# A change to a kernel

A Trainium2 kernel in Tile for eight cores. Each change is traced through the code before it is run; then its result is given, and at the end why.

## The inputs

From the reference program:

~~~python
kernel_name = 'mk_decoder_postln_d1_seqx_r8_6c7853'
~~~

The reference program's inputs, by name, type and shape, before any split over the cores:

~~~text
x: bfloat16 [32, 64, 256]
ctx_512: bfloat16 [32, 64, 64]
L0_attn_Wq: bfloat16 [256, 256]
L0_attn_bq: bfloat16 [256]
L0_attn_Wk: bfloat16 [256, 256]
L0_attn_bk: bfloat16 [256]
L0_attn_Wv: bfloat16 [256, 256]
L0_attn_bv: bfloat16 [256]
L0_attn_Wo: bfloat16 [256, 256]
L0_attn_bo: bfloat16 [256]
L0_attn_alibi_slopes: bfloat16 [16]
L0_ffn_gate_w: bfloat16 [64, 256]
L0_ffn_w_gate_up: bfloat16 [64, 352, 256]
L0_ffn_w_down: bfloat16 [64, 256, 176]
L0_ffn_ws_gate_up: bfloat16 [704, 256]
L0_ffn_ws_down: bfloat16 [256, 352]
~~~

## The kernel

This version passes the check below.

~~~python
import numpy as np
import concourse.bass as bass
from concourse import mybir
from concourse.kernels.custom_comms import mesh
BF = mybir.dt.bfloat16
F16 = mybir.dt.float16
F32 = mybir.dt.float32
ALU = mybir.AluOpType
AF = mybir.ActivationFunctionType
AX = mybir.AxisListType
C = 64
NEG = -30000.0
def input_shard_spec():
    ax = ("core_a", "core_b", "hbm")
    return {
        "x": (ax, None, None),
        "ctx_512": (ax, None, None),
        "L0_ffn_w_gate_up": (ax, None, None),
        "L0_ffn_w_down": (ax, None, None),
    }
def bc(ap, axis, n):
    u = ap.unsqueeze(axis)
    shape = list(u.shape)
    shape[axis] = n
    return u.broadcast_to(shape)
def np_bf16(a):
    import ml_dtypes
    return np.asarray(a, dtype=np.float32).astype(ml_dtypes.bfloat16)
def kernel(tc, ins, outs):
    nc = tc.nc
    G = [list(range(8))]
    V, S, PL, PE = nc.vector, nc.scalar, nc.gpsimd, nc.tensor
    p = np.arange(128)
    ident_np = np.eye(128)
    tri_np = (p[:, None] < p[None, :]).astype(np.float32)
    causal_np = np.where((p[:, None] % 64) >= np.arange(64)[None, :], 0.0, NEG).astype(np.float16)
    kmask_np = (p[:, None] // 8 % 4 == np.arange(4)[None, :]).astype(np.float32)
    words = np.concatenate([
        np_bf16(ident_np).view(np.uint16), np_bf16(tri_np).view(np.uint16),
        causal_np.view(np.uint16), kmask_np.view(np.uint16).reshape(128, 8)], 1)
    import ml_dtypes
    ctab = nc.inline_tensor(np.ascontiguousarray(words).view(ml_dtypes.bfloat16), name="ctab")
    aug = np.zeros((3, 2, 4, 4, 32), np.float32)
    aug[2, 0, :, :, 17] = 1.0
    aug[1, 1, :, :, 16] = 1.0
    pos = np.tile(np.arange(64), 4)
    posr_np = np.stack([np.ones(256), pos, -pos])
    rtab = nc.inline_tensor(np_bf16(np.concatenate([aug.reshape(3, 1024), posr_np], 1)), name="rtab")
    sel_np = (np.arange(64)[:, None, None] % 32 == np.arange(8)[None, :, None]) * np.ones((64, 8, 64))
    stab = nc.inline_tensor(np_bf16(sel_np.reshape(64, 512)), name="stab")
    with tc.sbuf_pool(name="sb", bufs=1) as sb, tc.sbuf_pool(name="wk", bufs=2) as wk, \
            tc.psum_pool(name="ps", bufs=6) as ps, tc.psum_pool(name="pa", bufs=1) as pa:
        def T(shape, dt, name, tag=None):
            return sb.tile(shape, dt, name=name, tag=tag or name)
        def PS(shape, dt, name):
            return ps.tile(shape, dt, name=name, tag="ps")
        def zero(eng, ap):
            eng.memset(ap, 0.0)
        xflat = ins["x"][:].rearrange("b s d -> (b s) d")
        dum = T([128, 8], F32, "dum")
        augt = T([128, 2, 4, 128], BF, "augt")
        posr = T([128, 256], BF, "posr")
        WqP = T([128, 2, 2, 512], BF, "WqP", tag="QT")
        V.memset(augt[:].rearrange("p a g c -> p (a g c)").bitcast(F32), 0.0)
        V.memset(posr[:].bitcast(F32), 0.0)
        V.memset(dum[:], 0.0)
        S.activation(dum[:, 0:1], dum[:, 1:2], AF.Tanh)
        x_tm = T([128, 2, 256], BF, "x_tm")
        nc.scalar.dma_start(out=x_tm[:], in_=xflat.rearrange("(t p) d -> p t d", p=128))
        WT = {n: T([128, 2, 256], BF, n + "T") for n in ("Wq", "Wk", "Wv", "Wo")}
        for n in ("Wq", "Wk", "Wv", "Wo"):
            nc.sync.dma_start_transpose(out=WT[n][:], in_=ins["L0_attn_" + n][:, :])
        ct = T([128, 328], BF, "ct")
        nc.scalar.dma_start(out=ct[:], in_=ctab[:, :])
        ident, tri = ct[:, 0:128], ct[:, 128:256]
        cmt = ct[:, 256:320].bitcast(F16)
        cft = ct[:, 320:328].bitcast(F32)
        nc.scalar.dma_start(out=augt[0:3].rearrange("p a g c -> p (a g c)"), in_=rtab[:, 0:1024])
        nc.scalar.dma_start(out=posr[0:3], in_=rtab[:, 1024:1280])
        bia = T([1, 5, 256], BF, "bia")
        for i, n in enumerate(("bq", "bk", "bv", "bo")):
            PL.dma_start(out=bia[:, i, :], in_=ins["L0_attn_" + n][:].rearrange("(o c) -> o c", o=1))
        PL.dma_start(out=bia[:, 4, 0:16], in_=ins["L0_attn_alibi_slopes"][:].rearrange("(o h) -> o h", o=1))
        ctx_dup = T([128, 4, 64], BF, "ctx_dup")
        cb2 = ins["ctx_512"][:].rearrange("b s d -> s b d")
        PL.dma_start(out=ctx_dup[0:64], in_=cb2)
        PL.dma_start(out=ctx_dup[64:128], in_=cb2)
        sel = T([64, 8, 64], BF, "sel")
        PL.dma_start(out=sel[:], in_=stab[:, :].rearrange("p (h k) -> p h k", h=8))
        gT = T([128, 2, 64], BF, "gT")
        nc.sync.dma_start_transpose(out=gT[:], in_=ins["L0_ffn_gate_w"][:, :])
        wsT = T([128, 2, 704], BF, "wsT")
        nc.sync.dma_start_transpose(out=wsT[:], in_=ins["L0_ffn_ws_gate_up"][:, :])
        wgT = T([128, 2, 2816], BF, "wgT")
        nc.sync.dma_start_transpose(out=wgT[:], in_=ins["L0_ffn_w_gate_up"][:].rearrange("e f h -> (e f) h"))
        wd_flat = ins["L0_ffn_w_down"][:].rearrange("e h f -> (e h f)")
        wd_rows = ins["L0_ffn_w_down"][:].rearrange("e h f -> (e h) f")
        wsd = T([128, 3, 256], BF, "wsd")
        for m, c0 in enumerate((0, 128, 224)):
            nc.sync.dma_start_transpose(out=wsd[:, m:m + 1, :], in_=ins["L0_ffn_ws_down"][:, c0:c0 + 128])
        wd1 = T([128, 1, 2048], BF, "wd1")
        nc.sync.dma_start_transpose(out=wd1[:], in_=wd_rows[:, 0:128])
        wd2e = T([128, 1, 1792], BF, "wd2e")
        nc.sync.dma_start_transpose(
            out=wd2e[:], in_=wd_flat[112:112 + 1792 * 176].rearrange("(r f) -> r f", f=176)[:, 0:128])
        wd2o = T([128, 1, 2048], BF, "wd2o")
        nc.sync.dma_start_transpose(out=wd2o[:], in_=wd_rows[:, 48:176])
        engs = mybir.EngineType
        with tc.manual_schedule(engines={engs.PE, engs.Activation, engs.DVE, engs.Pool}):
            zero(V, WqP[:].rearrange("p w k c -> p (w k c)").bitcast(F32))
            V_bd = T([128, 4, 8, 34], BF, "V_bd")
            zero(PL, V_bd[:].rearrange("p b m c -> p (b m c)").bitcast(F32))
            bvt = T([128, 2, 256], BF, "bvt")
            zero(PL, bvt[:].rearrange("p a c -> p (a c)").bitcast(F32))
            ctx_bd = T([128, 4, 8, 18], BF, "ctx_bd")
            zero(PL, ctx_bd[:].rearrange("p b m c -> p (b m c)").bitcast(F32))
            for tl, c in ((V_bd, 32), (ctx_bd, 16)):
                PL.memset(tl[0:64, :, :, c:c + 1], 1.0)
                PL.memset(tl[64:128, :, :, c + 1:c + 2], 1.0)
            mhalf = T([128, 2], F32, "mhalf")
            PL.memset(mhalf[:], -0.5)
            onesm = T([128, 128], BF, "onesm")
            PL.memset(onesm[:], 1.0)
            lg = T([128, 2, 66], F32, "lg")
            SENT = -3.0e38
            PL.memset(lg[:, :, 64:66], SENT)
            a16 = lambda i: augt[0:1, i].rearrange("p g (i c) -> p i g c", i=4)
            qkT = [T([128, 4, 256], BF, f"qkT{w}") for w in range(2)]
            xT = T([128, 2, 256], BF, "xT")
            xTp = PS([128, 2, 256], BF, "xTp")
            for t in range(2):
                for kt in range(2):
                    PE.transpose(xTp[:, kt, t * 128:(t + 1) * 128], x_tm[:, t, kt * 128:(kt + 1) * 128], ident)
            V.tensor_copy(xT[:], xTp[:])
            for w, n in enumerate(("Wq", "Wk")):
                for kt in range(2):
                    V.tensor_copy(
                        WqP[:, w, kt, :].rearrange("p (g i c) -> p g i c", g=4, i=4)[:, :, :, 0:16],
                        WT[n][:, kt, :].rearrange("p (i g c) -> p g i c", i=4, g=4))
                V.tensor_copy(a16(w)[:, :, :, 0:16], bia[:, w, :].rearrange("p (i g c) -> p i g c", i=4, g=4))
                V.tensor_copy(a16(w)[:, :, :, 16 + w], bia[:, 4, 0:16].rearrange("p (i g) -> p i g", i=4))
            V.tensor_copy(bvt[0:1], bia[:, 2:4, :])
            for w, n in enumerate(("Wq", "Wk")):
                for half in range(2):
                    pq = PS([128, 2, 256], F32, "pq")
                    for gg in range(2):
                        g = half * 2 + gg
                        for kt in range(2):
                            PE.matmul(pq[:, gg, :], lhsT=WqP[:, w, kt, g * 128:(g + 1) * 128], rhs=xT[:, kt, :],
                                      start=(kt == 0), stop=False)
                        PE.matmul(pq[:, gg, :], lhsT=augt[:, w, g, :], rhs=posr[:, :], start=False, stop=True)
                    if half == 0:
                        V.tensor_copy(qkT[w][:, 0:2, :], pq[:])
                    else:
                        S.copy(qkT[w][:, 2:4, :], pq[:])
            qT, kT = qkT
            Sb = [PS([128, 2, 4, 64], F32, f"S{i}") for i in range(4)]
            th = T([128, 2, 16, 64], F16, "th", tag="A0")
            for t in range(2):
                for g in range(4):
                    for bb in range(2):
                        b = 2 * t + bb
                        for i in range(4):
                            PE.matmul(Sb[i][bb * 64:bb * 64 + 64, t, g, :],
                                      lhsT=qT[32 * i:32 * i + 18, g, b * 64:(b + 1) * 64],
                                      rhs=kT[32 * i:32 * i + 18, g, b * 64:(b + 1) * 64],
                                      start=True, stop=True, skip_group_check=True)
                for i in range(4):
                    S.activation(th[:, t, 4 * i:4 * i + 4, :], Sb[i][:, t], AF.Tanh, scale=1.0 / 120.0)
            ctx_rep = T([128, 2, 8, 4, 8], BF, "ctx_rep")
            for t in range(2):
                for bb in range(2):
                    PL.tensor_copy(ctx_rep[bb * 64:bb * 64 + 64, t],
                                   bc(ctx_dup[bb * 64:bb * 64 + 64, 2 * t + bb, :].rearrange("p (g d) -> p g d", g=8), 2, 4))
            PL.tensor_copy(ctx_bd[0:64, :, :, 0:8], ctx_dup[0:64].rearrange("p b (g d) -> p b g d", g=8))
            PL.tensor_copy(ctx_bd[64:128, :, :, 8:16], ctx_dup[64:128].rearrange("p b (g d) -> p b g d", g=8))
            pv = PS([128, 4, 128], F32, "pv")
            for b in range(4):
                for h2 in range(2):
                    for kt in range(2):
                        PE.matmul(pv[h2 * 64:h2 * 64 + 64, b, :], lhsT=xT[:, kt, b * 64:(b + 1) * 64],
                                  rhs=WT["Wv"][:, kt, :].rearrange("p (m h c) -> p m h c", m=8, h=2)[:, :, h2, :],
                                  start=(kt == 0), stop=False, skip_group_check=True)
                    PE.matmul(pv[h2 * 64:h2 * 64 + 64, b, :], lhsT=posr[:, 0:64],
                              rhs=bvt[:, 0, :].rearrange("p (m h c) -> p m h c", m=8, h=2)[:, :, h2, :],
                              start=False, stop=True, skip_group_check=True)
            pvv = pv[:].rearrange("p b (m c) -> p b m c", m=8)
            S.copy(V_bd[0:64, :, :, 0:16], pvv[0:64])
            S.copy(V_bd[64:128, :, :, 16:32], pvv[64:128])
            pc = PS([128, 2, 2, 128], BF, "pc")
            for t in range(2):
                for hh in range(2):
                    PE.transpose(pc[:, t, hh, :], ctx_rep[:, t].rearrange("p g r d -> p (g r d)")[:, hh * 128:(hh + 1) * 128], ident)
            ctxT = T([128, 2, 2, 128], BF, "ctxT")
            S.copy(ctxT[:], pc[:])
            km = T([128, 2, 2, 4, 128], BF, "km")
            def make_km():
                for h in range(4):
                    V.tensor_scalar(km[:, :, :, h].rearrange("p t h c -> p (t h) c"),
                                    ctxT[:].rearrange("p t h c -> p (t h) c"), cft[:, h:h + 1], None, op0=ALU.mult)
            thm = T([128, 2, 16, 64], F16, "thm", tag="A1")
            mf = T([128, 2, 16, 32], F16, "mf")
            mx = T([128, 2, 16], F32, "mx")
            ths = T([128, 2, 16, 64], F16, "ths", tag="A2")
            Pm = T([128, 2, 16, 64], BF, "Pm", tag="A3")
            oTs = T([128, 2, 256], BF, "oTs")
            x1 = T([128, 2, 256], F32, "x1")
            x1b = T([128, 2, 256], BF, "x1b")
            x1T = T([128, 2, 256], BF, "x1T")
            r2 = T([128, 2, 256], F32, "r2")
            x2 = T([128, 2, 256], F32, "x2")
            x2b = T([128, 2, 256], BF, "x2b")
            x2l = T([128, 2, 256], BF, "x2l")
            x2T = T([128, 2, 256], BF, "x2T")
            t8 = T([128, 2, 8], F32, "t8")
            nm = T([128, 2], F32, "nm")
            ex = T([128, 2, 64], F32, "ex")
            Z = T([128, 2], F32, "Z")
            rep = T([128, 2, 66], F32, "rep")
            mask = T([128, 2, 64], BF, "mask")
            PL.memset(t8[:, :, :], SENT)
            iot = T([128, 2, C, 8], BF, "iot")
            PL.iota(iot[:], pattern=[[0, 2], [1, C], [0, 8]], base=1, channel_multiplier=0, allow_small_or_imprecise_dtypes=True)
            def ln_stats(r, nm_, t):
                st = T([128, 6], F32, f"{nm_}st{t}")
                mv = T([128, 2], F32, f"{nm_}mv{t}")
                ve = T([128, 1], F32, f"{nm_}ve{t}")
                rstd = T([128, 1], F32, f"{nm_}rstd{t}")
                V.bn_stats(st[:], r)
                V.bn_aggr(mv[:], st[:])
                V.tensor_scalar(ve[:], mv[:, 1:2], 1e-5, None, op0=ALU.add)
                PL.tensor_tensor(rstd[:], ve[:], mhalf[:, 0:1], op=ALU.pow)
                return mv, rstd
            def ln_apply(r, st, nm_, t, out_bf, out_f32=None):
                mv, rstd = st
                V.tensor_scalar(out_bf, r, mv[:, 0:1], rstd[:], op0=ALU.subtract, op1=ALU.mult)
                if out_f32 is not None:
                    nb = T([128, 1], F32, f"{nm_}nb{t}")
                    V.scalar_tensor_tensor(nb[:], mv[:, 0:1], -1.0, rstd[:], op0=ALU.mult, op1=ALU.mult)
                    S.activation(out_f32, r, AF.Identity, bias=nb[:], scale=rstd[:])
            nmxs = [T([128, 4, 32], BF, f"nmx{t}") for t in range(2)]
            for t in range(2):
                zero(PL, nmxs[t][:].rearrange("p i c -> p (i c)").bitcast(F32))
            def chain(t):
                V.tensor_tensor(thm[:, t], th[:, t], bc(cmt, 1, 16), op=ALU.add)
                V.tensor_tensor(mf[:, t], thm[:, t, :, 0:32], thm[:, t, :, 32:64], op=ALU.max)
                V.tensor_tensor(mf[:, t, :, 0:16], mf[:, t, :, 0:16], mf[:, t, :, 16:32], op=ALU.max)
                V.tensor_reduce(mx[:, t], mf[:, t, :, 0:16], axis=AX.X, op=ALU.max)
                V.tensor_tensor(ths[:, t], thm[:, t], bc(mx[:, t], 2, 64), op=ALU.subtract)
                S.activation(Pm[:, t], ths[:, t], AF.Exp, scale=30.0)
                yield
                pt = PS([128, 8, 128], BF, "pt")
                for m in range(8):
                    PE.transpose(pt[:, m, :], Pm[:, t, 2 * m:2 * m + 2, :].rearrange("p h k -> p (h k)"), ident)
                PT = wk.tile([128, 8, 128], BF, name="PT", tag="PT")
                V.tensor_copy(PT[:], pt[:])
                yield
                po = PS([128, 8, 34], F32, "po")
                for m in range(8):
                    for bb in range(2):
                        PE.matmul(po[bb * 64:bb * 64 + 64, m, :], lhsT=PT[:, m, bb * 64:bb * 64 + 64],
                                  rhs=V_bd[:, 2 * t + bb, m, :], start=True, stop=True, skip_group_check=True)
                rs = wk.tile([128, 8, 2], F32, name="rs", tag="rs")
                V.reciprocal(rs[:], po[:, :, 32:34])
                ob = wk.tile([128, 256], BF, name="ob", tag="ob")
                V.tensor_tensor(ob[:].rearrange("p (m h d) -> p m h d", m=8, h=2),
                                po[:, :, 0:32].rearrange("p m (h d) -> p m h d", h=2), bc(rs[:], 3, 16), op=ALU.mult)
                yield
                wo = PS([128, 256], F32, "wo")
                PE.matmul(wo[:], lhsT=ident, rhs=x_tm[:, t], start=True, stop=False)
                PE.matmul(wo[:], lhsT=posr[:, 0:128], rhs=bvt[:, 1, :], start=False, stop=False)
                pot = PS([128, 2, 128], BF, "pot")
                for kt in range(2):
                    PE.transpose(pot[:, kt, :], ob[:, kt * 128:(kt + 1) * 128], ident)
                V.tensor_copy(oTs[:, :, t * 128:(t + 1) * 128], pot[:])
                yield
                for kt in range(2):
                    PE.matmul(wo[:], lhsT=oTs[:, kt, t * 128:(t + 1) * 128], rhs=WT["Wo"][:, kt, :],
                              start=False, stop=(kt == 1))
                st = ln_stats(wo[:], "l1", t)
                yield
                ln_apply(wo[:], st, "l1", t, x1b[:, t], x1[:, t])
                x1Tp = PS([128, 2, 128], BF, "x1Tp")
                for hh in range(2):
                    PE.transpose(x1Tp[:, hh, :], x1b[:, t, hh * 128:(hh + 1) * 128], ident)
                V.tensor_copy(x1T[:, :, t * 128:(t + 1) * 128], x1Tp[:])
                yield
                nmx = nmxs[t]
                Px = T([128, 32, 64], BF, f"Px{t}", tag=f"Y{t}")
                pss = []
                for i in range(4):
                    if t == 1 and i >= 2:
                        pp = pa.tile([128, 2, 4, 64], F32, name=f"pss{t}{i}", tag=f"acc{i - 2}")
                    else:
                        pp = PS([128, 2, 4, 64], F32, "pss")
                    pss.append(pp)
                for hh in range(2):
                    for bb in range(2):
                        for i in range(4):
                            PE.matmul(pss[i][bb * 64:bb * 64 + 64, hh],
                                      lhsT=x1T[32 * i:32 * i + 32, hh, t * 128 + bb * 64:t * 128 + bb * 64 + 64],
                                      rhs=km[32 * i:32 * i + 32, t, hh, :, bb * 64:bb * 64 + 64],
                                      start=(hh == 0), stop=False, skip_group_check=True)
                PXT = T([128, 16, 128], BF, f"PXT{t}", tag=f"Y{2 + t}")
                flat = [p_[:].rearrange("p h r k -> p (h r) k") for p_ in pss]
                for hf in range(2):
                    for i in (2 * hf, 2 * hf + 1):
                        V.tensor_reduce(nmx[:, i, 0:8], flat[i], axis=AX.X, op=ALU.max, negate=True)
                    pnm = PS([64, 128], BF, "pnm")
                    PE.transpose(pnm[:], nmx[:, 2 * hf:2 * hf + 2, :].rearrange("p i c -> p (i c)"), ident)
                    yield
                    nmT = T([64, 128], BF, f"nmT{t}{hf}")
                    V.tensor_copy(nmT[:], pnm[:])
                    for i2 in range(2):
                        PE.matmul(flat[2 * hf + i2], lhsT=nmT[32 * i2:32 * i2 + 8, :], rhs=sel[32 * i2:32 * i2 + 8],
                                  start=False, stop=True, skip_group_check=True)
                    for i in (2 * hf, 2 * hf + 1):
                        S.activation(Px[:, i * 8:i * 8 + 8], flat[i], AF.Exp, scale=float(1.0 / np.sqrt(8.0)))
                yield
                for hf in range(2):
                    pt = PS([128, 8, 128], BF, "ptx")
                    for m in range(8):
                        PE.transpose(pt[:, m, :], Px[:, 16 * hf + 2 * m:16 * hf + 2 * m + 2, :].rearrange("p h k -> p (h k)"), ident)
                    if hf == 0:
                        V.tensor_copy(PXT[:, 8 * hf:8 * hf + 8], pt[:])
                    else:
                        S.copy(PXT[:, 8 * hf:8 * hf + 8], pt[:])
                    yield
                pox = PS([128, 16, 18], F32, "pox")
                for m in range(16):
                    i, hh, rp = m // 4, m // 2 % 2, m % 2
                    for bb in range(2):
                        PE.matmul(pox[bb * 64:bb * 64 + 64, hh * 8 + i * 2 + rp, :], lhsT=PXT[:, m, bb * 64:bb * 64 + 64],
                                  rhs=ctx_bd[:, 2 * t + bb, hh * 4 + i, :], start=True, stop=True, skip_group_check=True)
                rx = wk.tile([128, 16, 2], F32, name="rx", tag="rx")
                V.reciprocal(rx[:], pox[:, :, 16:18])
                xo = wk.tile([128, 256], F32, name="xo", tag="xo")
                V.tensor_tensor(xo[:].rearrange("p (m h d) -> p m h d", m=16, h=2),
                                pox[:, :, 0:16].rearrange("p m (h d) -> p m h d", h=2), bc(rx[:], 3, 8), op=ALU.mult)
                V.tensor_tensor(r2[:, t], xo[:], x1[:, t], op=ALU.add)
                st = ln_stats(r2[:, t], "l2", t)
                yield
                ln_apply(r2[:, t], st, "l2", t, x2b[:, t], x2[:, t])
                x2Tp = PS([128, 2, 128], BF, "x2Tp")
                for hh in range(2):
                    PE.transpose(x2Tp[:, hh, :], x2b[:, t, hh * 128:(hh + 1) * 128], ident)
                V.tensor_copy(x2T[:, :, t * 128:(t + 1) * 128], x2Tp[:])
                yield
                plg = PS([128, 64], F32, "plg")
                for hh in range(2):
                    PE.matmul(plg[:], lhsT=x2T[:, hh, t * 128:(t + 1) * 128], rhs=gT[:, hh, :], start=(hh == 0), stop=(hh == 1))
                V.tensor_copy(lg[:, t, 0:64], plg[:])
                t8r = T([128, 8], F32, f"t8r{t}")
                V.max(t8r[:], lg[:, t, 0:64])
                V.tensor_copy(t8[:, t, 0:6], t8r[:, 0:6])
                V.match_replace(rep[:, t, :], in_to_replace=t8[:, t, :], in_values=lg[:, t, :], imm_value=3.0e38)
                V.tensor_scalar(mask[:, t], rep[:, t, 0:64], 3.0e38, None, op0=ALU.is_equal)
                V.tensor_scalar(nm[:, t:t + 1], t8r[:, 0:1], -1.0, None, op0=ALU.mult)
                S.activation(ex[:, t, :], lg[:, t, 0:64], AF.Exp, bias=nm[:, t:t + 1], accum_out=Z[:, t:t + 1])
                yield
            pgs = {}
            def shared_up(t):
                for m, c0 in enumerate((0, 128, 224)):
                    if t == 0:
                        pgs[m] = PS([128, 2, 256], F32, "pgs")
                    for gu in range(2):
                        for hh in range(2):
                            PE.matmul(pgs[m][:, gu, t * 128:(t + 1) * 128], lhsT=wsT[:, hh, gu * 352 + c0:gu * 352 + c0 + 128],
                                      rhs=x2T[:, hh, t * 128:(t + 1) * 128], start=(hh == 0), stop=(hh == 1))
            chains = [chain(0), chain(1)]
            def step(t):
                next(chains[t], None)
            NSTEP = 14
            step(0)
            step(1)
            make_km()
            step(0)
            for k in range(2, NSTEP):
                step(0)
                if k == NSTEP - 1:
                    shared_up(0)
                step(1)
                if k == 7:
                    zero(PL, wsd[0:32, 2, :].bitcast(F32))
                    for ap in (wd2e[0:16, 0, :], wd2e[64:128, 0, :], wd2o[0:64, 0, :], wd2o[64:80, 0, :]):
                        zero(PL, ap.bitcast(F32))
            step(1)
            shared_up(1)
            for t in range(2):
                for _ in chains[t]:
                    raise AssertionError("chain not finished")
            S.activation(dum[:, 2:3], ex[:, 1, 0:1], AF.Silu)
            em = T([128, 2, 64], F32, "em")
            SS = T([128, 2], F32, "SS")
            den = T([128, 2], F32, "den")
            wgt = T([128, 2, 4, 2, 8], BF, "wgt")
            rank = T([128, 2, 4, 2, 8], BF, "rank")
            prk = PS([128, 2, 64], F32, "prk")
            PE.matmul(prk[:, 0, :], lhsT=tri, rhs=mask[:, 0, :], start=True, stop=True)
            PE.matmul(prk[:, 1, :], lhsT=tri, rhs=mask[:, 1, :], start=True, stop=False)
            PE.matmul(prk[:, 1, :], lhsT=onesm[:, :], rhs=mask[:, 0, :], start=False, stop=True)
            jes = lambda ap: ap.rearrange("p (s j e) -> p j e s", s=8, j=4)
            for t in range(2):
                V.scalar_tensor_tensor(rank[:, t], jes(prk[:, t]), 1.0, jes(mask[:, t]), op0=ALU.add, op1=ALU.mult)
            P = T([128, 2, 4, 2, C, 8], BF, "P")
            xsend = [T([128, 8, 2, 128], BF, f"xsend{j}", tag=f"XS{j}") for j in range(4)]
            xrecv = [T([128, 8, 2, 128], BF, f"xrecv{j}", tag=f"A{j}") for j in range(4)]
            ysend = [T([128, 8, 256], BF, f"ysend{j}", tag=f"XS{j}") for j in range(4)]
            yrecv = [T([128, 8, 256], BF, f"yrecv{j}", tag=f"Y{j}") for j in range(4)]
            sact = T([128, 3, 256], BF, "sact")
            QT = T([128, 2, 4, 8, 128], BF, "QT")
            acc = {}
            def make_p(j):
                for t in range(2):
                    V.tensor_tensor(P[:, t, j], iot[:], bc(rank[:, t, j], 2, C), op=ALU.is_equal)
            def dispatch(j):
                for hf in range(2):
                    for hh in range(2):
                        pd = PS([128, 4, 2, 64], F32, "pd")
                        for t in range(2):
                            PE.matmul(pd[:], lhsT=x2b[:, t, hh * 128:(hh + 1) * 128],
                                      rhs=P[:, t, j].rearrange("p e c s -> p s e c")[:, hf * 4:hf * 4 + 4],
                                      start=(t == 0), stop=(t == 1))
                        dst = xsend[j][:, hf * 4:hf * 4 + 4, hh, :]
                        src = pd[:].rearrange("p s e c -> p s (e c)")
                        if hh == 0 and hf == 0:
                            V.tensor_copy(dst, src)
                        else:
                            S.copy(dst, src)
                mesh.tile_mesh_alltoall_device(tc, xrecv[j][:].rearrange("p r h c -> p r (h c)"),
                                               xsend[j][:].rearrange("p r h c -> p r (h c)"),
                                               "R p S f -> S p R f", replica_groups=G, stream=f"x{j}")
            def shared_act():
                for m in range(3):
                    ssil = wk.tile([128, 256], BF, name="ssil", tag="ob")
                    S.activation(ssil[:], pgs[m][:, 0, :], AF.Silu)
                    V.tensor_tensor(sact[:, m, :], pgs[m][:, 1, :], ssil[:], op=ALU.mult)
            def shared_down():
                for t in range(2):
                    acc[t] = pa.tile([128, 256], F32, name=f"acc{t}", tag=f"acc{t}")
                    for m in range(3):
                        PE.matmul(acc[t][:], lhsT=sact[:, m, t * 128:(t + 1) * 128], rhs=wsd[:, m, :], start=(m == 0), stop=False,
                                  skip_group_check=True)
                    for r in (x2b, x2l):
                        PE.matmul(acc[t][:], lhsT=ident, rhs=r[:, t], start=False, stop=False, skip_group_check=True)
            Qs = {}
            def make_q(j):
                for t in range(2):
                    Q = wk.tile([128, 128, 8], BF, name="Q", tag="Q")
                    V.tensor_tensor(Q[:].rearrange("p (e c) s -> p e c s", e=2), P[:, t, j], bc(wgt[:, t, j], 2, C), op=ALU.mult)
                    Qs[t] = Q
            def make_qt(j):
                for t in range(2):
                    pq = PS([128, 8, 128], BF, "pqt")
                    for R in range(8):
                        PE.transpose(pq[:, R, :], Qs[t][:, :, R], ident)
                    S.copy(QT[:, t, j], pq[:])
                if j < 3:
                    make_q(j + 1)
            def combine(t, j):
                for R in range(8):
                    PE.matmul(acc[t][:], lhsT=QT[:, t, j, R, :], rhs=yrecv[j][:, R, :], start=False,
                              stop=(j == 3 and R == 7), skip_group_check=True)
            acts = {j: {} for j in range(4)}
            def glu(gu, tag):
                sg = wk.tile([128, 8, C], BF, name="sg", tag="sg")
                a = wk.tile([128, 8, C], BF, name=tag, tag=tag)
                S.activation(sg[:], gu[0][:], AF.Silu)
                V.tensor_tensor(a[:], gu[1][:], sg[:], op=ALU.mult)
                return a
            def up_rem(j):
                gu = []
                for k in range(2):
                    pg = PS([128, 8, C], F32, f"pr{k}")
                    for hh in range(2):
                        for e2 in range(2):
                            c0 = (2 * j + e2) * 352 + k * 176 + 112
                            PE.matmul(pg[e2 * 64:e2 * 64 + 64], lhsT=wgT[:, hh, c0:c0 + 64],
                                      rhs=xrecv[j][:, :, hh, e2 * 64:(e2 + 1) * 64], start=(hh == 0), stop=(hh == 1))
                    gu.append(pg)
                acts[j]["r"] = glu(gu, "a2")
            def up_main(j):
                for e2 in range(2):
                    e = 2 * j + e2
                    gu = []
                    for k in range(2):
                        pg = PS([128, 8, C], F32, f"pg{k}")
                        for hh in range(2):
                            PE.matmul(pg[:], lhsT=wgT[:, hh, e * 352 + k * 176:e * 352 + k * 176 + 128],
                                      rhs=xrecv[j][:, :, hh, e2 * 64:(e2 + 1) * 64], start=(hh == 0), stop=(hh == 1))
                        gu.append(pg)
                    acts[j][e2] = glu(gu, f"a1{e2}")
            def down(j):
                for rp in range(4):
                    py = PS([128, 2, 256], F32, "py")
                    for r2_ in range(2):
                        r = rp * 2 + r2_
                        for e2 in range(2):
                            e = 2 * j + e2
                            PE.matmul(py[e2 * 64:e2 * 64 + 64, r2_, :], lhsT=acts[j][e2][:, r, :], rhs=wd1[:, 0, e * 256:(e + 1) * 256],
                                      start=True, stop=False, skip_group_check=True)
                        for e2 in range(2):
                            e = 2 * j + e2
                            w2 = wd2e if e2 == 0 else wd2o
                            PE.matmul(py[e2 * 64:e2 * 64 + 64, r2_, :], lhsT=acts[j]["r"][:, r, :], rhs=w2[:, 0, e * 256:(e + 1) * 256],
                                      start=False, stop=True, skip_group_check=True)
                    if rp % 2 == 0:
                        V.tensor_copy(ysend[j][:, rp * 2:rp * 2 + 2, :], py[:])
                    else:
                        S.copy(ysend[j][:, rp * 2:rp * 2 + 2, :], py[:])
                mesh.tile_mesh_alltoall_device(tc, yrecv[j][:], ysend[j][:], "R p S f -> S p R f", replica_groups=G, stream=f"y{j}")
            o = outs[0][:].rearrange("b s d -> (b s) d").rearrange("(r t p) d -> t p r d", p=128, t=2)
            of = T([128, 2, 256], BF, "of")
            def finish(t):
                st = ln_stats(acc[t][:], "l3", t)
                ln_apply(acc[t][:], st, "l3", t, of[:, t])
                every = T([128, 8, 256], BF, f"every{t}")
                for p0 in (0, 64):
                    mesh.tile_mesh_allgather_device(tc, every[p0:p0 + 64], of[p0:p0 + 64, t], "R p f -> S p R f",
                                                    replica_groups=G, stream=f"o{t}{p0}")
                    (nc.sync if p0 == 0 else nc.scalar).dma_start(out=o[t][p0:p0 + 64], in_=every[p0:p0 + 64])
            make_p(0)
            for t in range(2):
                PL.tensor_tensor(x2l[:, t], x2[:, t], x2b[:, t], op=ALU.subtract)
            make_p(1)
            dispatch(0)
            make_p(2)
            dispatch(1)
            make_p(3)
            dispatch(2)
            V.tensor_tensor(em[:], ex[:], mask[:], op=ALU.mult)
            V.tensor_reduce(SS[:], em[:], axis=AX.X, op=ALU.add)
            V.scalar_tensor_tensor(den[:], Z[:], 1e-20, SS[:], op0=ALU.mult, op1=ALU.add)
            V.reciprocal(den[:], den[:])
            for t in range(2):
                V.tensor_scalar(wgt[:, t], jes(em[:, t]), den[:, t:t + 1], None, op0=ALU.mult)
            dispatch(3)
            make_q(0)
            shared_act()
            up_rem(0)
            up_main(0)
            shared_down()
            up_rem(1)
            up_main(1)
            make_qt(0)
            down(0)
            up_rem(2)
            up_main(2)
            make_qt(1)
            down(1)
            up_rem(3)
            up_main(3)
            make_qt(2)
            combine(0, 0)
            down(2)
            make_qt(3)
            down(3)
            for t, j in ((1, 0), (0, 1), (0, 2), (1, 1), (0, 3), (1, 2), (1, 3)):
                combine(t, j)
                if j == 3:
                    finish(t)
~~~

## The check

Each version is built for the chip and then run in the instruction-level simulator with its race detector on. The run must end, and the outputs must be finite and agree with the reference within bounds. A version can fail by a data race, a semaphore race, a deadlock, NaN or inf, wrong values, a read of memory that it has not written, or a refusal by the build. The simulator fills memory that was never written with NaN and refuses most reads of bytes that still belong to an earlier tile. Tile gives a tile its slot at its first write; tiles of one tag take their slots in the order in which the code first writes them, while other ready work may be reordered; a deadlock over slots is found when the kernel is built.

## Change 1, to the kernel above

~~~diff
--- before.py
+++ after.py
@@ -9,6 +9,7 @@
 AF = mybir.ActivationFunctionType
 AX = mybir.AxisListType
 C = 64
+CAP = 24
 NEG = -30000.0
 def input_shard_spec():
     ax = ("core_a", "core_b", "hbm")
@@ -35,17 +36,18 @@
     tri_np = (p[:, None] < p[None, :]).astype(np.float32)
     causal_np = np.where((p[:, None] % 64) >= np.arange(64)[None, :], 0.0, NEG).astype(np.float16)
     kmask_np = (p[:, None] // 8 % 4 == np.arange(4)[None, :]).astype(np.float32)
-    words = np.concatenate([
-        np_bf16(ident_np).view(np.uint16), np_bf16(tri_np).view(np.uint16),
-        causal_np.view(np.uint16), kmask_np.view(np.uint16).reshape(128, 8)], 1)
-    import ml_dtypes
-    ctab = nc.inline_tensor(np.ascontiguousarray(words).view(ml_dtypes.bfloat16), name="ctab")
-    aug = np.zeros((3, 2, 4, 4, 32), np.float32)
+    pos = np.tile(np.arange(64), 4)
+    posr_np = np.zeros((128, 256))
+    posr_np[0], posr_np[1], posr_np[2] = 1.0, pos, -pos
+    aug = np.zeros((128, 2, 4, 4, 32), np.float32)
     aug[2, 0, :, :, 17] = 1.0
     aug[1, 1, :, :, 16] = 1.0
-    pos = np.tile(np.arange(64), 4)
-    posr_np = np.stack([np.ones(256), pos, -pos])
-    rtab = nc.inline_tensor(np_bf16(np.concatenate([aug.reshape(3, 1024), posr_np], 1)), name="rtab")
+    import ml_dtypes
+    words = np.concatenate([
+        np_bf16(ident_np).view(np.uint16), np_bf16(tri_np).view(np.uint16), causal_np.view(np.uint16),
+        np_bf16(posr_np).view(np.uint16), kmask_np.view(np.uint16).reshape(128, 8)], 1)
+    ctab = nc.inline_tensor(np.ascontiguousarray(words).view(ml_dtypes.bfloat16), name="ctab")
+    rtab = nc.inline_tensor(np_bf16(aug.reshape(128, 1024)), name="rtab")
     sel_np = (np.arange(64)[:, None, None] % 32 == np.arange(8)[None, :, None]) * np.ones((64, 8, 64))
     stab = nc.inline_tensor(np_bf16(sel_np.reshape(64, 512)), name="stab")
     with tc.sbuf_pool(name="sb", bufs=1) as sb, tc.sbuf_pool(name="wk", bufs=2) as wk, \
@@ -59,24 +61,21 @@
         xflat = ins["x"][:].rearrange("b s d -> (b s) d")
         dum = T([128, 8], F32, "dum")
         augt = T([128, 2, 4, 128], BF, "augt")
-        posr = T([128, 256], BF, "posr")
         WqP = T([128, 2, 2, 512], BF, "WqP", tag="QT")
-        V.memset(augt[:].rearrange("p a g c -> p (a g c)").bitcast(F32), 0.0)
-        V.memset(posr[:].bitcast(F32), 0.0)
         V.memset(dum[:], 0.0)
-        S.activation(dum[:, 0:1], dum[:, 1:2], AF.Tanh)
         x_tm = T([128, 2, 256], BF, "x_tm")
         nc.scalar.dma_start(out=x_tm[:], in_=xflat.rearrange("(t p) d -> p t d", p=128))
         WT = {n: T([128, 2, 256], BF, n + "T") for n in ("Wq", "Wk", "Wv", "Wo")}
         for n in ("Wq", "Wk", "Wv", "Wo"):
             nc.sync.dma_start_transpose(out=WT[n][:], in_=ins["L0_attn_" + n][:, :])
-        ct = T([128, 328], BF, "ct")
+        ct = T([128, 584], BF, "ct")
         nc.scalar.dma_start(out=ct[:], in_=ctab[:, :])
         ident, tri = ct[:, 0:128], ct[:, 128:256]
         cmt = ct[:, 256:320].bitcast(F16)
-        cft = ct[:, 320:328].bitcast(F32)
-        nc.scalar.dma_start(out=augt[0:3].rearrange("p a g c -> p (a g c)"), in_=rtab[:, 0:1024])
-        nc.scalar.dma_start(out=posr[0:3], in_=rtab[:, 1024:1280])
+        posr = ct[:, 320:576]
+        cft = ct[:, 576:584].bitcast(F32)
+        nc.scalar.dma_start(out=augt[:].rearrange("p a g c -> p (a g c)"), in_=rtab[:, :])
+        S.activation(dum[:, 0:1], dum[:, 1:2], AF.Tanh)
         bia = T([1, 5, 256], BF, "bia")
         for i, n in enumerate(("bq", "bk", "bv", "bo")):
             PL.dma_start(out=bia[:, i, :], in_=ins["L0_attn_" + n][:].rearrange("(o c) -> o c", o=1))
@@ -148,7 +147,7 @@
                         for kt in range(2):
                             PE.matmul(pq[:, gg, :], lhsT=WqP[:, w, kt, g * 128:(g + 1) * 128], rhs=xT[:, kt, :],
                                       start=(kt == 0), stop=False)
-                        PE.matmul(pq[:, gg, :], lhsT=augt[:, w, g, :], rhs=posr[:, :], start=False, stop=True)
+                        PE.matmul(pq[:, gg, :], lhsT=augt[:, w, g, :], rhs=posr, start=False, stop=True)
                     if half == 0:
                         V.tensor_copy(qkT[w][:, 0:2, :], pq[:])
                     else:
@@ -221,6 +220,7 @@
             PL.memset(t8[:, :, :], SENT)
             iot = T([128, 2, C, 8], BF, "iot")
             PL.iota(iot[:], pattern=[[0, 2], [1, C], [0, 8]], base=1, channel_multiplier=0, allow_small_or_imprecise_dtypes=True)
+            PL.memset(iot[:, :, CAP:, :], -999.0)
             def ln_stats(r, nm_, t):
                 st = T([128, 6], F32, f"{nm_}st{t}")
                 mv = T([128, 2], F32, f"{nm_}mv{t}")
@@ -402,6 +402,14 @@
             jes = lambda ap: ap.rearrange("p (s j e) -> p j e s", s=8, j=4)
             for t in range(2):
                 V.scalar_tensor_tensor(rank[:, t], jes(prk[:, t]), 1.0, jes(mask[:, t]), op0=ALU.add, op1=ALU.mult)
+            pcn = PS([128, 64], F32, "pcn")
+            for t in range(2):
+                PE.matmul(pcn[:], lhsT=onesm[:, :], rhs=mask[:, t, :], start=(t == 0), stop=(t == 1))
+            cnt = T([1, 64], BF, "cnt")
+            S.copy(cnt[:], pcn[0:1, :])
+            cnts = T([1, 8, 64], BF, "cnts")
+            mxc = T([1, 1], F32, "mxc")
+            mxi = T([1, 1], mybir.dt.int32, "mxi")
             P = T([128, 2, 4, 2, C, 8], BF, "P")
             xsend = [T([128, 8, 2, 128], BF, f"xsend{j}", tag=f"XS{j}") for j in range(4)]
             xrecv = [T([128, 8, 2, 128], BF, f"xrecv{j}", tag=f"A{j}") for j in range(4)]
@@ -410,9 +418,9 @@
             sact = T([128, 3, 256], BF, "sact")
             QT = T([128, 2, 4, 8, 128], BF, "QT")
             acc = {}
-            def make_p(j):
+            def make_p(j, rk):
                 for t in range(2):
-                    V.tensor_tensor(P[:, t, j], iot[:], bc(rank[:, t, j], 2, C), op=ALU.is_equal)
+                    V.tensor_tensor(P[:, t, j], iot[:], bc(rk[:, t, j], 2, C), op=ALU.is_equal)
             def dispatch(j):
                 for hf in range(2):
                     for hh in range(2):
@@ -455,12 +463,10 @@
                     for R in range(8):
                         PE.transpose(pq[:, R, :], Qs[t][:, :, R], ident)
                     S.copy(QT[:, t, j], pq[:])
-                if j < 3:
-                    make_q(j + 1)
-            def combine(t, j):
+            def combine(t, j, last=False):
                 for R in range(8):
                     PE.matmul(acc[t][:], lhsT=QT[:, t, j, R, :], rhs=yrecv[j][:, R, :], start=False,
-                              stop=(j == 3 and R == 7), skip_group_check=True)
+                              stop=(last and R == 7), skip_group_check=True)
             acts = {j: {} for j in range(4)}
             def glu(gu, tag):
                 sg = wk.tile([128, 8, C], BF, name="sg", tag="sg")
@@ -511,22 +517,22 @@
                 mesh.tile_mesh_alltoall_device(tc, yrecv[j][:], ysend[j][:], "R p S f -> S p R f", replica_groups=G, stream=f"y{j}")
             o = outs[0][:].rearrange("b s d -> (b s) d").rearrange("(r t p) d -> t p r d", p=128, t=2)
             of = T([128, 2, 256], BF, "of")
+            every = [T([128, 8, 256], BF, f"every{t}") for t in range(2)]
             def finish(t):
                 st = ln_stats(acc[t][:], "l3", t)
                 ln_apply(acc[t][:], st, "l3", t, of[:, t])
-                every = T([128, 8, 256], BF, f"every{t}")
-                for p0 in (0, 64):
-                    mesh.tile_mesh_allgather_device(tc, every[p0:p0 + 64], of[p0:p0 + 64, t], "R p f -> S p R f",
+                for p0, n in (((0, 128),) if t == 0 else ((0, 64), (64, 64))):
+                    mesh.tile_mesh_allgather_device(tc, every[t][p0:p0 + n], of[p0:p0 + n, t], "R p f -> S p R f",
                                                     replica_groups=G, stream=f"o{t}{p0}")
-                    (nc.sync if p0 == 0 else nc.scalar).dma_start(out=o[t][p0:p0 + 64], in_=every[p0:p0 + 64])
-            make_p(0)
+                    (nc.sync if p0 == 0 else nc.scalar).dma_start(out=o[t][p0:p0 + n], in_=every[t][p0:p0 + n])
+            make_p(0, rank)
             for t in range(2):
                 PL.tensor_tensor(x2l[:, t], x2[:, t], x2b[:, t], op=ALU.subtract)
-            make_p(1)
+            make_p(1, rank)
             dispatch(0)
-            make_p(2)
+            make_p(2, rank)
             dispatch(1)
-            make_p(3)
+            make_p(3, rank)
             dispatch(2)
             V.tensor_tensor(em[:], ex[:], mask[:], op=ALU.mult)
             V.tensor_reduce(SS[:], em[:], axis=AX.X, op=ALU.add)
@@ -536,6 +542,7 @@
                 V.tensor_scalar(wgt[:, t], jes(em[:, t]), den[:, t:t + 1], None, op0=ALU.mult)
             dispatch(3)
             make_q(0)
+            mesh.tile_mesh_allgather_device(tc, cnts[:], cnt[:], "R p f -> S p R f", replica_groups=G, stream="n")
             shared_act()
             up_rem(0)
             up_main(0)
@@ -543,19 +550,50 @@
             up_rem(1)
             up_main(1)
             make_qt(0)
+            make_q(1)
             down(0)
             up_rem(2)
             up_main(2)
             make_qt(1)
+            make_q(2)
             down(1)
             up_rem(3)
             up_main(3)
             make_qt(2)
+            make_q(3)
+            V.tensor_reduce(mxc[:], cnts[:].rearrange("p r e -> p (r e)"), axis=AX.X, op=ALU.max)
+            V.tensor_copy(mxi[:], mxc[:])
             combine(0, 0)
             down(2)
             make_qt(3)
             down(3)
             for t, j in ((1, 0), (0, 1), (0, 2), (1, 1), (0, 3), (1, 2), (1, 3)):
-                combine(t, j)
+                combine(t, j, j == 3)
                 if j == 3:
                     finish(t)
+            load = nc.values_load(mxi[0:1, 0:1], min_val=0, max_val=256)
+            rank2 = T([128, 2, 4, 2, 8], BF, "rank2")
+            def extra(n):
+                V.tensor_scalar(rank2[:].rearrange("p t j e s -> p (t j e s)"), rank[:].rearrange("p t j e s -> p (t j e s)"),
+                                -float(CAP * n), None, op0=ALU.add)
+                for j in range(4):
+                    xsend[j] = T([128, 8, 2, 128], BF, f"xs{n}{j}", tag=f"XS{j}")
+                    xrecv[j] = T([128, 8, 2, 128], BF, f"xr{n}{j}", tag=f"A{j}")
+                    make_p(j, rank2)
+                    dispatch(j)
+                    make_q(j)
+                    make_qt(j)
+                    up_rem(j)
+                    up_main(j)
+                    ysend[j] = T([128, 8, 256], BF, f"ys{n}{j}", tag=f"XS{j}")
+                    yrecv[j] = T([128, 8, 256], BF, f"yr{n}{j}", tag=f"Y{j}")
+                    down(j)
+                    for t in range(2):
+                        combine(t, j, j == 3)
+                for t in range(2):
+                    finish(t)
+                if (n + 1) * CAP < 256:
+                    with tc.If(load > (n + 1) * CAP):
+                        extra(n + 1)
+            with tc.If(load > CAP):
+                extra(1)
~~~

### Trace

1. Hunks in order.
   - `CAP = 24` is added.
   - The constant tables are repacked: `posr` moves into `ct`, now 584 wide, and `rtab` becomes 128 x 1024.
   - Two memsets and one small load vanish, and the Tanh warm-up moves.
   - `rhs=posr` replaces `posr[:, :]`.
   - A Pool memset writes `iot[:, :, CAP:, :]`.
   - `pcn` (tag `ps`), `cnt`, `cnts`, `mxc` and `mxi` are new.
   - `make_p` takes `rk`, `make_q` leaves `make_qt`, and `combine` takes `last`.
   - `every` is allocated once per t, and t=0 gathers 128 partitions at once.
   - A gather on stream `n`, a max, a register load, `rank2` and the recursive `extra(n)` under `tc.If` are added.

2. Tables. The columns of `words` are 128+128+64+256+8 = 584, matching `ct`. The slices are ident 0:128, tri 128:256, cmt 256:320, posr 320:576 and cft 576:584. The fp32 view starts at byte 1152, a multiple of 4, and holds four values, as `cft[:, h:h + 1]` needs. `posr_np` is zero outside rows 0 to 2, so the removed memset is covered. `aug` covers all 128 rows, so the load writes every byte of `augt`, and the `a16` copies overwrite row 0 later as tracked writes. No unwritten byte is left here.

3. Warm-up. `S.activation(dum[:, 0:1], dum[:, 1:2], AF.Tanh)` still follows `V.memset(dum[:], 0.0)`. Only its place in the Activation queue changes.

4. Does the truncated `iot` still match correctly? Slots 0..23 hold 1..24, and slots 24..63 hold -999, which bf16 rounds to -1000. Ranks are 0 for unselected tokens, else 1..256, all exact in bf16. In round 0 only ranks 1..24 match. Iota and memset are neighbours on Pool and write the same tile. The Trainium skill's GPSIMD page says consecutive Pool instructions are not a barrier between cores, but each core writes only its own 16 partitions in both, so the overlap stays within one core, and the write-after-write is tracked.

5. Rounds. `rank2 = rank - 24n`. At n=1, ranks 25..48 become 1..24, and unselected tokens become -24. At n=5, ranks 121..144 match. At n=10, unselected tokens are -240, still far from -1000, and ranks 241..256 become 1..16. The recursion stops because 11*24 = 264 is not below 256. Every rank falls in exactly one round, so no token is lost or added twice.

6. Is the branch taken, and alike on all cores? The mean load is 256*6/64 = 24, so the largest of 512 counts lies above 24 and `extra(1)` runs. `pcn` sums both masks over all partitions; `cnt` holds integers up to 256, exact in bf16. `cnts` gathers all eight cores' counts, so every core gets the same maximum and takes the same branches. No core waits in a collective that another skips.

7. New operands. `S.copy(cnt[:], pcn[0:1, :])` is a PSUM read by ScalarE, which is legal. The reduce is a free-axis max on VectorE into fp32, and the conversion to int32 is exact below 2^24. `mxi` is written before `values_load` reads it, inside the 0..256 bounds. The lowering of `values_load` and of `tc.If` under `manual_schedule` is not printed.

8. PSUM slots. The `ps` tag has six. `pgs[0..2]` hold three until `shared_act`; `prk` and `pcn` are short-lived, each released by a reader with no dependence on later tiles. `pd` follows with at least one slot coming free. `up_main` needs two at once, which the remaining three allow. By `extra`, `pgs` is gone. Does `pcn` stall the ring? Its only reader, `S.copy(cnt...)`, stands right after it, so no.

9. Does accumulation survive `finish`? `acc[t]` sits alone in its `pa` bank. Round 0 ends with `stop=True`. The PSUM page says `last_mm` has no observable effect and the bits stay set until the next `first_mm` in that bank. `combine` always uses `start=False`, and no other tile takes tag `acc0` or `acc1`. VectorE reads change no bits. Round 1 therefore adds to the full sum, and its writes come after `bn_stats` and `tensor_scalar` as tracked write-after-read. The second `finish` normalizes the completed sum.

10. Tags within `extra`. For each j, the new `xsend` takes `XS{j}` after the old `ysend` has been sent; the new `xrecv` takes `A{j}` after `up_main` of the old; then `ysend` takes `XS{j}` after `dispatch` sends, and `yrecv` takes `Y{j}` after the old `combine`. Each predecessor's last reader comes earlier in program order, so no cycle appears. The lists are rebound before `dispatch` and `down` index them. `Q` has two buffers and `make_qt` consumes both before the next `make_q`. The moved `make_q(1..3)` calls sit right after the `make_qt` that held them, so that order is unchanged.

11. Can reused streams mix rounds? Streams `x{j}`, `y{j}` and `o..` now run once per taken round. A peer's second write into `xrecv[j]` must be preceded by this core's tile being free, hence by the first round's wait and its readers. How `mesh` keeps that handshake is not printed, and a counter shared between rounds is the remaining exposure.

12. Are the double output stores ordered? Round 0 stores partial results from `every[t]`. The second gather writes the same tile, so it must follow completion of the first store's read, and the second store follows the gather. Each half also keeps its issuing queue. Issue order alone would not order two DMAs, as the DMA page warns; the chain through `every[t]` does, given that the gather's ready signal honours the tile dependency. For t=0 the shapes are 128 partitions on both sides.

13. Empty slots. Slots 24..63 send zeros because P is zero there and the dispatch matmul writes them. Silu of zero times zero is zero, the down projection gives zero, and QT is zero as well. Nothing non-finite arises.

14. Space. `ct` gains 512 bytes as `posr` leaves; `rank2` adds 256, `cnt` 128, `cnts` 1024, and two tiny tiles follow. Recursive tiles reuse existing tags. The kernel's own tiles come to about 190,000 bytes of roughly 212,992, so they leave room.

15. Weighing. No printed line yields a certain fault. The riskiest new access is the second gather into `every[t]` with its store to `o[t]`, closed by the reuse of that one tile in `(nc.sync if p0 == 0 else nc.scalar).dma_start(out=o[t][p0:p0 + n], in_=every[t][p0:p0 + n])`. What remains uncertain is unprinted: collectives under nested `tc.If` and stream reuse, which could bring a refusal, a semaphore race or a hang. The forecast is a pass.

Verdict before the run: it passes the check (chance of passing: 63 in 100).

### Result

The version passed the check.

## Why change 1 passed

A near version deadlocked:

~~~text
concourse.bass_interp.DeadlockException: Deadlock detected!
Tile ysend0_812 (needed by I-1066, InstTensorCopy from kernel.py::514) is waiting for a slot of tag 'XS0' of pool 'sb' (bufs=1); all of that tag's slots are held by xsend0_804.
Tile pg0_1118 (needed by I-1119, InstMatmult from kernel.py::495) is waiting for a slot of tag 'ps' of pool 'ps' (bufs=6); all of that tag's slots are held by pr0_1104, pr1_1109, py_1057, py_1067, py_1077, py_1087.
If the tiles on a line above must be live at the same time, raise bufs= for their tag or give some of them another tag.
[cut]
~~~

From that version to this one:

~~~diff
--- before.py
+++ after.py
@@ -578,4 +578,6 @@
                                 -float(CAP * n), None, op0=ALU.add)
                 for j in range(4):
+                    xsend[j] = T([128, 8, 2, 128], BF, f"xs{n}{j}", tag=f"XS{j}")
+                    xrecv[j] = T([128, 8, 2, 128], BF, f"xr{n}{j}", tag=f"A{j}")
                     make_p(j, rank2)
                     dispatch(j)
@@ -584,4 +586,6 @@
                     up_rem(j)
                     up_main(j)
+                    ysend[j] = T([128, 8, 256], BF, f"ys{n}{j}", tag=f"XS{j}")
+                    yrecv[j] = T([128, 8, 256], BF, f"yr{n}{j}", tag=f"Y{j}")
                     down(j)
                     for t in range(2):
~~~

The easiest place to break was tile lifetime across rounds. Tags `XS{j}`, `A{j}` and `Y{j}` sit in pool `sb` with `bufs=1`, and `XS0` serves both the send tile of `dispatch(0)` and that of `down(0)`. By the code and the deadlock message, a slot is freed only after its tile's last access, while tiles of one tag get the slot in first-write order.

The near version lacked the four lines that create fresh tiles in `extra`. Its `dispatch(j)` still wrote and sent the old `xsend[j]`, so xsend0_804 stayed live past round 0, while ysend0_812 needed that slot in round 0's `down(0)`. The message reports the wait itself: I-1066 waits for `XS0`, held by xsend0_804. Its second line is likely a knock-on: the four `py` tiles of `down(0)` cannot be copied out, and with pr0_1104 and pr1_1109 they fill the six `ps` slots, so pg0_1118 waits.

Here `xsend[j] = T([128, 8, 2, 128], BF, f"xs{n}{j}", tag=f"XS{j}")` ends the old tile's life at round 0's exchange, and `ysend[j] = T(...)` does the same before the next `down(j)`. The `xrecv` and `yrecv` lines treat `A{j}` and `Y{j}` alike; the printed part of the message names neither tag, and removing single lines was not run. That deadlock was found at build, so nothing reached a chip.

The trace in hindsight. The forecast was right. Step 10 decided it: each old tile's last reader precedes the new tile's first write, and the lists are rebound before use. Step 15 ranked `every[t]` above it as riskiest.

Step 9 is false in "no other tile takes tag `acc0` or `acc1`": chain 1 places `pss12` and `pss13` there through `tag=f"acc{i - 2}"`. Their last reads, the Exp activations, come before `acc[t]` is first written, so its conclusion stands.

Step 6's "the largest of 512 counts lies above 24" does not follow from a mean of 24; only at least 24 is certain.

Steps 7, 11 and 12 rested on unprinted lowering or `mesh` handshakes. The pass settles that build and simulator accept them here, not what a chip does.

To carry over. When a block of code is repeated as a later round, check each tile whose one-slot tag another tile takes before that round: the round must create a fresh tile, or the tag needs a higher `bufs=` or one of the tiles another tag; otherwise the old one stays live past the tile waiting for its slot.
